# Rebalanced embedding lookup: ten one-hot tables, sixteen gathered tables in a three-tile buffer, a new step order and moved start-up copies

A Trainium2 kernel in raw Bass, reviewed for correctness before it was run.

## The reference

~~~python
import numpy as np
import jax
import jax.numpy as jnp
def _softmax(x, axis=-1):
    return jax.nn.softmax(x, axis=axis)
def _gelu(x):
    return jax.nn.gelu(x, approximate=True)
def _silu(x):
    return jax.nn.silu(x)
def _sigmoid(x):
    return jax.nn.sigmoid(x)
def _layernorm(x, axis=-1, eps=1e-05):
    m = jnp.mean(x, axis=axis, keepdims=True)
    v = jnp.var(x, axis=axis, keepdims=True)
    return (x - m) / jnp.sqrt(v + eps)
def _scatter_add(tgt, idx, src, axis=0):
    return tgt.at[idx].add(src)
def _segment_sum(src, seg, n):
    return jax.ops.segment_sum(src, seg, n)
kernel_name = 'mk_dlrm_tower_d1_rec_r8_937e51'
def setup_inputs(seed: int=0):
    np.random.seed(seed)
    _w = jnp.asarray
    def _rec_inputs():
        import jax
        import jax.numpy as jnp
        _tk = jax.random.key(seed)
        ids = jnp.stack([jax.random.randint(jax.random.fold_in(_tk, 200 + f), (512,), 0, v, jnp.int32) for f, v in enumerate([1250, 1000, 1250, 125000, 12500, 1250, 1000, 1000, 12500, 12500, 1000, 1250, 12500, 1000, 12500, 1000, 1000, 1250, 12500, 12500, 1250, 1000, 1000, 12500, 1000, 1000])], axis=1)
        tbl_0 = 0.05 * jax.random.normal(jax.random.fold_in(_tk, 500 + 0), (1250, 128), jnp.float32)
        tbl_1 = 0.05 * jax.random.normal(jax.random.fold_in(_tk, 500 + 1), (1000, 128), jnp.float32)
        tbl_2 = 0.05 * jax.random.normal(jax.random.fold_in(_tk, 500 + 2), (1250, 128), jnp.float32)
        tbl_3 = 0.05 * jax.random.normal(jax.random.fold_in(_tk, 500 + 3), (125000, 128), jnp.float32)
        tbl_4 = 0.05 * jax.random.normal(jax.random.fold_in(_tk, 500 + 4), (12500, 128), jnp.float32)
        tbl_5 = 0.05 * jax.random.normal(jax.random.fold_in(_tk, 500 + 5), (1250, 128), jnp.float32)
        tbl_6 = 0.05 * jax.random.normal(jax.random.fold_in(_tk, 500 + 6), (1000, 128), jnp.float32)
        tbl_7 = 0.05 * jax.random.normal(jax.random.fold_in(_tk, 500 + 7), (1000, 128), jnp.float32)
        tbl_8 = 0.05 * jax.random.normal(jax.random.fold_in(_tk, 500 + 8), (12500, 128), jnp.float32)
        tbl_9 = 0.05 * jax.random.normal(jax.random.fold_in(_tk, 500 + 9), (12500, 128), jnp.float32)
        tbl_10 = 0.05 * jax.random.normal(jax.random.fold_in(_tk, 500 + 10), (1000, 128), jnp.float32)
        tbl_11 = 0.05 * jax.random.normal(jax.random.fold_in(_tk, 500 + 11), (1250, 128), jnp.float32)
        tbl_12 = 0.05 * jax.random.normal(jax.random.fold_in(_tk, 500 + 12), (12500, 128), jnp.float32)
        tbl_13 = 0.05 * jax.random.normal(jax.random.fold_in(_tk, 500 + 13), (1000, 128), jnp.float32)
        tbl_14 = 0.05 * jax.random.normal(jax.random.fold_in(_tk, 500 + 14), (12500, 128), jnp.float32)
        tbl_15 = 0.05 * jax.random.normal(jax.random.fold_in(_tk, 500 + 15), (1000, 128), jnp.float32)
        tbl_16 = 0.05 * jax.random.normal(jax.random.fold_in(_tk, 500 + 16), (1000, 128), jnp.float32)
        tbl_17 = 0.05 * jax.random.normal(jax.random.fold_in(_tk, 500 + 17), (1250, 128), jnp.float32)
        tbl_18 = 0.05 * jax.random.normal(jax.random.fold_in(_tk, 500 + 18), (12500, 128), jnp.float32)
        tbl_19 = 0.05 * jax.random.normal(jax.random.fold_in(_tk, 500 + 19), (12500, 128), jnp.float32)
        tbl_20 = 0.05 * jax.random.normal(jax.random.fold_in(_tk, 500 + 20), (1250, 128), jnp.float32)
        tbl_21 = 0.05 * jax.random.normal(jax.random.fold_in(_tk, 500 + 21), (1000, 128), jnp.float32)
        tbl_22 = 0.05 * jax.random.normal(jax.random.fold_in(_tk, 500 + 22), (1000, 128), jnp.float32)
        tbl_23 = 0.05 * jax.random.normal(jax.random.fold_in(_tk, 500 + 23), (12500, 128), jnp.float32)
        tbl_24 = 0.05 * jax.random.normal(jax.random.fold_in(_tk, 500 + 24), (1000, 128), jnp.float32)
        tbl_25 = 0.05 * jax.random.normal(jax.random.fold_in(_tk, 500 + 25), (1000, 128), jnp.float32)
        _rk = jax.random.fold_in(_tk, 7)
        r_dense_features = -0.000520686 + 1.00062 * jax.random.normal(jax.random.fold_in(_rk, 101), (512, 128), jnp.float32)
        W_top1 = 0.0405887 * jax.random.normal(jax.random.fold_in(_tk, 801), (607, 512), jnp.float32)
        W_top2 = 0.0441942 * jax.random.normal(jax.random.fold_in(_tk, 802), (512, 256), jnp.float32)
        W_top3 = 0.0625 * jax.random.normal(jax.random.fold_in(_tk, 803), (256, 1), jnp.float32)
        b_top1 = jnp.zeros((512,), jnp.float32)
        b_top2 = jnp.zeros((256,), jnp.float32)
        return (r_dense_features, ids, tbl_0, tbl_1, tbl_2, tbl_3, tbl_4, tbl_5, tbl_6, tbl_7, tbl_8, tbl_9, tbl_10, tbl_11, tbl_12, tbl_13, tbl_14, tbl_15, tbl_16, tbl_17, tbl_18, tbl_19, tbl_20, tbl_21, tbl_22, tbl_23, tbl_24, tbl_25, W_top1, b_top1, W_top2, b_top2, W_top3)
    r_dense_features, ids, tbl_0, tbl_1, tbl_2, tbl_3, tbl_4, tbl_5, tbl_6, tbl_7, tbl_8, tbl_9, tbl_10, tbl_11, tbl_12, tbl_13, tbl_14, tbl_15, tbl_16, tbl_17, tbl_18, tbl_19, tbl_20, tbl_21, tbl_22, tbl_23, tbl_24, tbl_25, W_top1, b_top1, W_top2, b_top2, W_top3 = _rec_inputs()
    def _L0_rec_setup():
        import jax, jax.numpy as jnp
        import numpy as np
        NUM_SPARSE = 26
        EMBED_DIM = 128
        BATCH = 2048
        key = jax.random.key(seed)
        k1, k2 = jax.random.split(key)
        dense_features = jax.random.normal(k1, (BATCH, EMBED_DIM), dtype=jnp.float32)
        sparse_features = jax.random.normal(k2, (BATCH, NUM_SPARSE, EMBED_DIM), dtype=jnp.float32)
        return {'dense_features': dense_features, 'sparse_features': sparse_features}
    _L0_rec_all = _L0_rec_setup()
    _L0_rec_in = {k: v for k, v in _L0_rec_all.items() if k in ()}
    del _L0_rec_all
    return {'r_dense_features': r_dense_features, 'ids': ids, 'tbl_0': tbl_0, 'tbl_1': tbl_1, 'tbl_2': tbl_2, 'tbl_3': tbl_3, 'tbl_4': tbl_4, 'tbl_5': tbl_5, 'tbl_6': tbl_6, 'tbl_7': tbl_7, 'tbl_8': tbl_8, 'tbl_9': tbl_9, 'tbl_10': tbl_10, 'tbl_11': tbl_11, 'tbl_12': tbl_12, 'tbl_13': tbl_13, 'tbl_14': tbl_14, 'tbl_15': tbl_15, 'tbl_16': tbl_16, 'tbl_17': tbl_17, 'tbl_18': tbl_18, 'tbl_19': tbl_19, 'tbl_20': tbl_20, 'tbl_21': tbl_21, 'tbl_22': tbl_22, 'tbl_23': tbl_23, 'tbl_24': tbl_24, 'tbl_25': tbl_25, 'W_top1': W_top1, 'b_top1': b_top1, 'W_top2': W_top2, 'b_top2': b_top2, 'W_top3': W_top3}
def reference(r_dense_features, ids, tbl_0, tbl_1, tbl_2, tbl_3, tbl_4, tbl_5, tbl_6, tbl_7, tbl_8, tbl_9, tbl_10, tbl_11, tbl_12, tbl_13, tbl_14, tbl_15, tbl_16, tbl_17, tbl_18, tbl_19, tbl_20, tbl_21, tbl_22, tbl_23, tbl_24, tbl_25, W_top1, b_top1, W_top2, b_top2, W_top3):
    import jax
    import jax.numpy as jnp
    def _L0_rec_ref(dense_features, sparse_features):
        import jax, jax.numpy as jnp
        import numpy as np
        NUM_SPARSE = 26
        EMBED_DIM = 128
        BATCH = 2048
        F = NUM_SPARSE + 1
        combined = jnp.concatenate([dense_features[:, None, :], sparse_features], axis=1)
        interactions = jnp.einsum('bfd,bgd->bfg', combined, combined)
        iu, ju = jnp.triu_indices(F, k=1)
        interactions_flat = interactions[:, iu, ju]
        return jnp.concatenate([dense_features, interactions_flat], axis=1)
    e = jnp.stack([tbl_0[ids[:, 0]], tbl_1[ids[:, 1]], tbl_2[ids[:, 2]], tbl_3[ids[:, 3]], tbl_4[ids[:, 4]], tbl_5[ids[:, 5]], tbl_6[ids[:, 6]], tbl_7[ids[:, 7]], tbl_8[ids[:, 8]], tbl_9[ids[:, 9]], tbl_10[ids[:, 10]], tbl_11[ids[:, 11]], tbl_12[ids[:, 12]], tbl_13[ids[:, 13]], tbl_14[ids[:, 14]], tbl_15[ids[:, 15]], tbl_16[ids[:, 16]], tbl_17[ids[:, 17]], tbl_18[ids[:, 18]], tbl_19[ids[:, 19]], tbl_20[ids[:, 20]], tbl_21[ids[:, 21]], tbl_22[ids[:, 22]], tbl_23[ids[:, 23]], tbl_24[ids[:, 24]], tbl_25[ids[:, 25]]], axis=1)
    z = _L0_rec_ref(r_dense_features, e)
    z = z.reshape(z.shape[0], -1)
    h = jnp.concatenate([z, r_dense_features], axis=1)
    h = jnp.maximum(h @ W_top1 + b_top1, 0.0)
    h = jnp.maximum(h @ W_top2 + b_top2, 0.0)
    y = h @ W_top3
    return y
_drawn_inputs = setup_inputs
def setup_inputs(seed=0):
    import zlib
    import numpy as np
    out = dict(_drawn_inputs(seed))
    spreads = {'b_top1': (0.0, 0.1), 'b_top2': (0.0, 0.1)}
    factors = {}
    for name, (base, spread) in spreads.items():
        noise = np.random.default_rng([zlib.crc32(name.encode()), seed]).standard_normal(out[name].shape)
        drawn = base * np.exp(spread * noise) if base else spread * noise
        out[name] = jnp.asarray(drawn.astype(out[name].dtype))
    for name, factor in factors.items():
        out[name] = (out[name] * factor).astype(out[name].dtype)
    return out
~~~

## The kernel before

This version passed the check below.

~~~python
from contextlib import ExitStack
import numpy as np
import concourse.bass as bass
from concourse import mybir
ALU = mybir.AluOpType
ACT = mybir.ActivationFunctionType
F32 = mybir.dt.float32
F32R = mybir.dt.float32r
I32 = mybir.dt.int32
U32 = mybir.dt.uint32
P = 128
BATCH, DIM, TABLES = 512, 128, 26
TILES = BATCH // P
FEATURES = TABLES + 1
H1, H2 = 512, 256
ROWS = [1250, 1000, 1250, 125000, 12500, 1250, 1000, 1000, 12500, 12500, 1000, 1250, 12500,
        1000, 12500, 1000, 1000, 1250, 12500, 12500, 1250, 1000, 1000, 12500, 1000, 1000]
ONEHOT = [1, 6, 7, 10, 13, 15, 16, 21, 22, 24, 25]
GATHERED = [t for t in range(TABLES) if t not in ONEHOT]
NOH, NG = len(ONEHOT), len(GATHERED)
CHUNKS = 8
PADDED_ROWS = P * CHUNKS
PARTS = 2
SLOT_FEATURE = [0] + [1 + t for t in ONEHOT] + [1 + t for t in GATHERED]
SLOTS = 32
REACH = FEATURES // 2
VECTORS = REACH + 1
QUADS = P // 4
UNITS = [(0, 8, 0), (8, 8, 1), (16, 8, 0), (24, 8, 1)]
REGION_BANKS = [2, 2]
BLOCKS = 4
CLASSES = -(-VECTORS // BLOCKS)
SCALAR_MOVES = (2, 3)
GROUP = 4
GROUPS = [list(range(g, min(g + GROUP, NG))) for g in range(0, NG, GROUP)]
RING = 4
GROUP_BEHIND = {1: 1, 3: 1, 4: 1, 6: 1, 7: 1, 9: 1, 10: 1}
LANDED_BEFORE_NEXT = (0, 1, 2, 3)
WARM_UP = 24
HALVES = 2
SPREAD_REGION = {"vector": 0, "scalar": 1}
SCALAR_CHUNKS = 1
FILL = 30
def class_vectors(k):
    return min(BLOCKS, VECTORS - BLOCKS * k)
def block_partitions(r):
    return 32 * sum(class_vectors(k) > r for k in range(CLASSES))
def plan_steps():
    groups = [("group", t, g) for t in range(TILES) for g in range(len(GROUPS))]
    def take(t, n):
        out = [x for x in groups[:n] if x[1] <= t]
        del groups[:len(out)]
        return out
    def front(i):
        return [("cast", i, 0)] if i < NOH else []
    def rest(i):
        return [("bcast", i), ("mark", i, 0), ("cast", i, 1), ("mark", i, 1)] if i < NOH else []
    steps = front(0) + rest(0) + front(1) + rest(1)
    for i in range(NOH):
        steps += front(i + 2) + [("onehot", i)] + rest(i + 2)
        if i == 0:
            steps.append(("dense",))
        steps += take(TILES, GROUP_BEHIND.get(i, 0))
    def grams(t):
        return take(t, len(GROUPS)) + [("gram", t, u) for u in range(len(UNITS))]
    def layers(t):
        return [("layer1", t, 0), ("layer1", t, 1), ("layer2", t)]
    steps += grams(0) + grams(1) + layers(0) + layers(1)
    steps += grams(2) + layers(2) + grams(3) + layers(3)
    return steps + [("turn",)]
STEPS = plan_steps()
def plan_ring():
    number, emptied_by = {}, {}
    for s in STEPS:
        if s[0] not in ("bcast", "cast", "mark", "gram"):
            number[s] = len(number)
            emptied_by[s] = "scalar"
            if s[0] == "layer2" or (s[0] == "layer1" and s[2] == 1) or (s[0] == "group" and s[1] > 1 and s[2] % 2):
                emptied_by[s] = "vector"
    return number, emptied_by
USE, EMPTIED_BY = plan_ring()
USES = sorted(USE, key=USE.get)
def emptied(engine, last_use):
    return sum(EMPTIED_BY[s] == engine for s in USES[:last_use + 1])
def build(nc, dense, ids_cols, ids_rows, tables, w_pairs, w_dense_a, w_dense_b, b1, w2, b2, w3, out):
    ctx = ExitStack()
    with ctx:
        def sb(name, shape, dt=F32):
            return ctx.enter_context(nc.sbuf_tensor(name, shape, dt))
        def sem(name):
            return ctx.enter_context(nc.semaphore(name))
        idx = sb("idx", [P, TILES * TABLES], I32)
        ids_in = sb("ids_in", [NOH, BATCH], I32)
        ids_r = sb("ids_r", [NOH, BATCH], F32R)
        pick = sb("pick", [NOH, NOH], F32R)
        row = sb("row", [P, CHUNKS])
        minus_row = sb("minus_row", [P, CHUNKS])
        ident = sb("ident", [P, P])
        dense_sb = sb("dense_sb", [P, TILES, DIM])
        gath = sb("gath", [P, 2, NG, DIM])
        xT = sb("xT", [P, TILES, QUADS, 4, SLOTS])
        table = sb("table", [P, 3, CHUNKS * DIM])
        parts = sb("parts", [P, 2, PARTS, CHUNKS * DIM], F32R)
        distance = sb("distance", [P, 2, BATCH])
        onehot = sb("onehot", [P, 2, CHUNKS, BATCH], F32R)
        overlaid = sb("overlaid", [P, REACH], I32)
        stage = sb("stage", [P, 2, 4, VECTORS, QUADS])
        pairs = sb("pairs", [P, 2, BLOCKS, P])
        wp = sb("wp", [P, BLOCKS, H1])
        wd = sb("wd", [P, 3, H1])
        denseT = sb("denseT", [P, BATCH])
        b1_sb = sb("b1_sb", [P, H1 // P])
        w2_sb = sb("w2_sb", [P, H1 // P, H2])
        b2_bc = sb("b2_bc", [P, H2])
        w3_bc = sb("w3_bc", [P, H2])
        h1T = sb("h1T", [P, 2, H1 // P, P])
        h2 = sb("h2", [P, H2])
        h2w = sb("h2w", [P, H2])
        y = sb("y", [P, TILES])
        y_rows = sb("y_rows", [TILES, P])
        bank = [ctx.enter_context(nc.psum_tensor(f"bank{i}", [P, 512], F32)) for i in range(RING)]
        gram = [ctx.enter_context(nc.psum_tensor(f"gram{i}", [P, 4 * banks, P], F32))
                for i, banks in enumerate(REGION_BANKS)]
        idx_loaded = sem("idx_loaded")
        ids_loaded = sem("ids_loaded")
        ids_rounded = sem("ids_rounded")
        pick_ready = sem("pick_ready")
        bcast_full = sem("bcast_full")
        table_loaded = [sem(f"table_loaded{i}") for i in range(NOH)]
        dense_loaded = sem("dense_loaded")
        wd_loaded = sem("wd_loaded")
        wp_loaded = sem("wp_loaded")
        b1_loaded = sem("b1_loaded")
        w2_loaded = sem("w2_loaded")
        b2_loaded = sem("b2_loaded")
        w3_loaded = sem("w3_loaded")
        rows_in = [[sem(f"rows_in{p}_{g}") for g in range(len(GROUPS))] for p in range(2)]
        ident_zeroed = sem("ident_zeroed")
        ident_ready = sem("ident_ready")
        row_ready = sem("row_ready")
        minus_row_ready = sem("minus_row_ready")
        pads_zeroed = sem("pads_zeroed")
        wd_summed = sem("wd_summed")
        distance_ready = sem("distance_ready")
        onehots_ready = {"scalar": sem("onehots_by_scalar"), "vector": sem("onehots_by_vector")}
        high_ready = sem("high_ready")
        parts_ready = sem("parts_ready")
        half_used = sem("half_used")
        bank_full = sem("bank_full")
        freed = {"scalar": sem("freed_by_scalar"), "vector": sem("freed_by_vector")}
        gram_full = sem("gram_full")
        base_copied = sem("base_copied")
        mask_filled = sem("mask_filled")
        mask_ready = sem("mask_ready")
        staged = sem("staged")
        moved = {"scalar": sem("moved_by_scalar"), "vector": sem("moved_by_vector")}
        denseT_copied = sem("denseT_copied")
        h2_biased = sem("h2_biased")
        y_ready = sem("y_ready")
        y_turned = sem("y_turned")
        y_stored = sem("y_stored")
        block = ctx.enter_context(nc.Block())
        @block.sync
        def _(sp):
            sp.dma_start(idx[:], ids_cols).then_inc(idx_loaded, 16)
            def load_table(i):
                if i >= 3:
                    sp.wait_ge(parts_ready, HALVES * (i - 2))
                sp.dma_start(table[:, i % 3, :], tables[ONEHOT[i]].rearrange("(p c) d -> p (c d)", c=CHUNKS)
                             ).then_inc(table_loaded[i], 16)
            load_table(0)
            load_table(1)
            sp.dma_start(dense_sb[:], dense).then_inc(dense_loaded, 16)
            load_table(2)
            sp.dma_start(wd[:, 0, :], w_dense_a).then_inc(wd_loaded, 16)
            sp.dma_start(wd[:, 1, :], w_dense_b).then_inc(wd_loaded, 16)
            for i in range(3, NOH):
                load_table(i)
            full = sum(block_partitions(r) == P for r in range(BLOCKS))
            last = block_partitions(BLOCKS - 1)
            sp.dma_start(wp[:, 0:full, :], w_pairs[:, 0:full, :]).then_inc(wp_loaded, 16)
            sp.dma_start(wp[0:last, full:BLOCKS, :], w_pairs[0:last, full:BLOCKS, :]).then_inc(wp_loaded, 16)
            sp.dma_start(b1_sb[:], b1).then_inc(b1_loaded, 16)
            sp.dma_start(w2_sb[:], w2).then_inc(w2_loaded, 16)
            sp.dma_start(b2_bc[:], b2.broadcast_to([P, H2])).then_inc(b2_loaded, 16)
            sp.dma_start(w3_bc[:], w3.broadcast_to([P, H2])).then_inc(w3_loaded, 16)
            sp.wait_ge(y_turned, 1)
            sp.dma_start(out.rearrange("(t p) o -> t (p o)", t=TILES), y_rows[:]).then_inc(y_stored, 16)
            sp.wait_ge(y_stored, 16)
        @block.gpsimd
        def _(pool):
            nc.gpsimd.memset(ident[:], 0.0).then_inc(ident_zeroed, 1)
            pool.wait_ge(ident_zeroed, 1)
            nc.gpsimd.affine_select(out=ident[:], in_=ident[:], compare_op=ALU.not_equal, fill=1.0, base=0,
                                    pattern=[[-1, P]], channel_multiplier=1).then_inc(ident_ready, 1)
            nc.gpsimd.iota(row[:], [[1, CHUNKS]], base=0, channel_multiplier=CHUNKS,
                           allow_small_or_imprecise_dtypes=True).then_inc(row_ready, 1)
            nc.gpsimd.iota(minus_row[:], [[-1, CHUNKS]], base=0, channel_multiplier=-CHUNKS,
                           allow_small_or_imprecise_dtypes=True).then_inc(minus_row_ready, 1)
            mask = overlaid[0:32, :]
            nc.gpsimd.memset(mask, 1).then_inc(mask_filled, 1)
            pool.wait_ge(mask_filled, 1)
            nc.gpsimd.affine_select(out=mask, in_=mask, compare_op=ALU.is_gt, fill=0.0, base=0,
                                    pattern=[[-1, REACH]], channel_multiplier=1).then_inc(mask_filled, 1)
            pool.wait_ge(mask_filled, 2)
            nc.gpsimd.affine_select(out=mask, in_=mask, compare_op=ALU.is_ge, fill=0.0, base=REACH,
                                    pattern=[[1, REACH]], channel_multiplier=-1).then_inc(mask_filled, 1)
            pool.wait_ge(idx_loaded, 16)
            for t in range(TILES):
                for g, group in enumerate(GROUPS):
                    if t >= 2:
                        pool.wait_ge(bank_full, USE[("group", t - 2, g)] + 1)
                    for s in group:
                        nc.gpsimd.indirect_dma_start(
                            gath[:, t % 2, s, :], None, tables[GATHERED[s]],
                            bass.IndirectOffsetOnAxis(
                                idx[:, t * TABLES + GATHERED[s]:t * TABLES + GATHERED[s] + 1].bitcast(U32), 0),
                        ).then_inc(rows_in[t % 2][g], 16)
                    if g in LANDED_BEFORE_NEXT:
                        pool.wait_ge(rows_in[t % 2][g], 16 * len(group) * (t // 2 + 1))
        def unit_columns(s, first, n):
            _, t, u = s
            first_quad, quads, region = UNITS[u]
            return (stage[:, t % 2, :, 0:n, first_quad:first_quad + quads],
                    gram[region][:, 0:quads, 0:4 * FEATURES].rearrange("p q (j c) -> p j c q", j=4)[:, :, first:first + n, :])
        def bcast_bank(i, engine):
            n = BATCH // P
            return gram[SPREAD_REGION[engine]][:, i % 2 * n:i % 2 * n + n, :].rearrange("p a b -> p (a b)")
        def half_chunks(half):
            n = CHUNKS // HALVES
            chunks = list(range(half * n, half * n + n))
            return chunks[:n - SCALAR_CHUNKS], chunks[n - SCALAR_CHUNKS:]
        def half_columns(half):
            n = CHUNKS * DIM // HALVES
            return slice(half * n, half * n + n)
        def moves(t, classes):
            for k in classes:
                for j in range(4):
                    n = class_vectors(k)
                    yield (pairs[32 * k:32 * k + 32, t % 2, 0:n, QUADS * j:QUADS * j + QUADS],
                           stage[32 * j:32 * j + 32, t % 2, j, BLOCKS * k:BLOCKS * k + n, :])
        def feature_bank(s):
            src = bank[USE[s] % RING]
            if s[0] == "dense":
                return (xT[:, :, :, :, 0].rearrange("p t q j -> p t j q"),
                        src[:].rearrange("p (t j q) -> p t j q", t=TILES, j=4))
            if s[0] == "onehot":
                return (xT[:, :, :, :, 1 + s[1]].rearrange("p t q j -> p t j q"),
                        src[:].rearrange("p (t j q) -> p t j q", t=TILES, j=4))
            _, t, g = s
            s0, n = 1 + NOH + GROUPS[g][0], len(GROUPS[g])
            return (xT[:, t, :, :, s0:s0 + n].rearrange("p q j s -> p s j q"),
                    src[:, 0:n * P].rearrange("p (s j q) -> p s j q", s=n, j=4))
        def hidden(s):
            _, t, half = s
            for n in range(H1 // P // HALVES):
                c = half * (H1 // P // HALVES) + n
                yield h1T[:, t % 2, c, :], bank[USE[s] % RING][:, n * P:(n + 1) * P], b1_sb[:, c:c + 1]
        @block.scalar
        def _(act):
            act.dma_start(ids_in[:], ids_rows).then_inc(ids_loaded, 16)
            act.wait_ge(ident_ready, 1)
            nc.scalar.copy(pick[:], ident[0:NOH, 0:NOH]).then_inc(pick_ready, 1)
            act.wait_ge(ids_loaded, 16)
            nc.scalar.copy(ids_r[:], ids_in[:]).then_inc(ids_rounded, 1)
            act.wait_ge(minus_row_ready, 1)
            for s in STEPS:
                if s in USE and EMPTIED_BY[s] == "scalar":
                    act.wait_ge(bank_full, USE[s] + 1)
                if s[0] == "cast":
                    _, i, half = s
                    act.wait_ge(table_loaded[i], 16)
                    if i >= 2:
                        if half == 0:
                            act.wait_ge(half_used, i - 1)
                        else:
                            act.wait_ge(bank_full, USE[("onehot", i - 2)] + 1)
                    c = half_columns(half)
                    nc.scalar.copy(parts[:, i % 2, 0, c], table[:, i % 3, c]).then_inc(high_ready, 1)
                elif s[0] == "mark":
                    _, i, half = s
                    if half == 0:
                        act.wait_ge(bcast_full, i + 1)
                    for k, c in enumerate(half_chunks(half)[1]):
                        n = (HALVES * i + half) * SCALAR_CHUNKS + k
                        if n >= 2:
                            act.wait_ge(onehots_ready["scalar"], n - 1)
                        nc.scalar.activation(distance[:, n % 2, :], bcast_bank(i, "scalar"), ACT.Abs,
                                             bias=minus_row[:, c:c + 1]).then_inc(distance_ready, 1)
                        act.wait_ge(distance_ready, n + 1)
                        nc.scalar.activation(onehot[:, i % 2, c, :], distance[:, n % 2, :], ACT.Relu, bias=1.0,
                                             scale=-1.0).then_inc(onehots_ready["scalar"], 1)
                elif s[0] == "gram":
                    n = len(UNITS) * s[1] + s[2]
                    act.wait_ge(gram_full, n + 1)
                    t, u = s[1:]
                    if t >= 2 and u == 0:
                        act.wait_ge(moved["vector"], t - 1)
                    dst, src = unit_columns(s, REACH, VECTORS)
                    nc.scalar.copy(dst, src).then_inc(base_copied, 1)
                    if u == len(UNITS) - 1:
                        if t >= 2:
                            act.wait_ge(bank_full, USE[("layer1", t - 2, 1)] + 1)
                        act.wait_ge(staged, n + 1)
                        for dst, src in moves(t, SCALAR_MOVES):
                            last = nc.scalar.copy(dst, src)
                        last.then_inc(moved["scalar"], 1)
                elif s[0] == "layer1" and EMPTIED_BY[s] == "scalar":
                    if s == ("layer1", 0, 0):
                        act.wait_ge(b1_loaded, 16)
                    if s[1] >= 2:
                        act.wait_ge(bank_full, USE[("layer2", s[1] - 2)] + 1)
                    for dst, src, bias in hidden(s):
                        last = nc.scalar.activation(dst, src, ACT.Relu, bias=bias)
                    last.then_inc(freed["scalar"], 1)
                elif s[0] == "turn":
                    nc.scalar.copy(y_rows[:], bank[USE[s] % RING][0:TILES, 0:P]).then_inc(y_turned, 1)
                elif s in USE and EMPTIED_BY[s] == "scalar":
                    if s[0] == "dense":
                        nc.scalar.copy(denseT[:], bank[USE[s] % RING][:]).then_inc(denseT_copied, 1)
                    dst, src = feature_bank(s)
                    nc.scalar.copy(dst, src).then_inc(freed["scalar"], 1)
        @block.vector
        def _(dve):
            nc.vector.memset(xT[:, :, :, :, FEATURES:SLOTS], 0.0).then_inc(pads_zeroed, 1)
            dve.wait_ge(row_ready, 1)
            dve.wait_ge(mask_filled, 3)
            for j in range(1, 4):
                nc.vector.tensor_copy(overlaid[32 * j:32 * j + 32, :], overlaid[0:32, :]).then_inc(mask_ready, 1)
            for s in STEPS:
                if s in USE and EMPTIED_BY[s] == "vector":
                    dve.wait_ge(bank_full, USE[s] + 1)
                if s[0] == "cast":
                    _, i, half = s
                    dve.wait_ge(high_ready, HALVES * i + half + 1)
                    c = half_columns(half)
                    nc.vector.tensor_tensor(parts[:, i % 2, 1, c], table[:, i % 3, c],
                                            parts[:, i % 2, 0, c].bitcast(F32), ALU.subtract).then_inc(parts_ready, 1)
                elif s[0] == "mark":
                    _, i, half = s
                    if half == 0:
                        dve.wait_ge(bcast_full, i + 1)
                    for c in half_chunks(half)[0]:
                        last = nc.vector.tensor_scalar(onehot[:, i % 2, c, :], bcast_bank(i, "vector"),
                                                       row[:, c:c + 1], None, ALU.is_equal)
                    last.then_inc(onehots_ready["vector"], 1)
                elif s[0] == "gram":
                    n = len(UNITS) * s[1] + s[2]
                    if n == 0:
                        dve.wait_ge(mask_ready, 3)
                    t, u = s[1:]
                    dve.wait_ge(base_copied, n + 1)
                    dst, src = unit_columns(s, 0, REACH)
                    mask = overlaid[:].unsqueeze(1).unsqueeze(3).broadcast_to([P, 4, REACH, UNITS[u][1]])
                    nc.vector.copy_predicated(dst, mask, src).then_inc(staged, 1)
                    if u == len(UNITS) - 1:
                        if t >= 2:
                            dve.wait_ge(bank_full, USE[("layer1", t - 2, 1)] + 1)
                        dve.wait_ge(staged, n + 1)
                        for dst, src in moves(t, [k for k in range(CLASSES) if k not in SCALAR_MOVES]):
                            last = nc.vector.tensor_copy(dst, src)
                        last.then_inc(moved["vector"], 1)
                elif s[0] == "layer1" and EMPTIED_BY[s] == "vector":
                    if s == ("layer1", 0, 1):
                        dve.wait_ge(b1_loaded, 16)
                    if s[1] >= 2:
                        dve.wait_ge(bank_full, USE[("layer2", s[1] - 2)] + 1)
                    for dst, src, bias in hidden(s):
                        last = nc.vector.tensor_scalar(dst, src, bias, 0.0, ALU.add, ALU.max)
                    last.then_inc(freed["vector"], 1)
                elif s[0] == "layer2":
                    t = s[1]
                    if t == 0:
                        dve.wait_ge(b2_loaded, 16)
                        dve.wait_ge(w3_loaded, 16)
                    else:
                        dve.wait_ge(y_ready, t)
                    nc.vector.tensor_tensor(h2[:], bank[USE[s] % RING][:, 0:H2], b2_bc[:], ALU.add
                                            ).then_inc(freed["vector"], 1)
                    dve.wait_ge(freed["vector"], emptied("vector", USE[s]))
                    nc.vector.scalar_tensor_tensor(out=h2w[:], in0=h2[:], scalar=0.0, in1=w3_bc[:], op0=ALU.max,
                                                   op1=ALU.mult, accum_out=y[:, t:t + 1]).then_inc(y_ready, 1)
                elif s in USE and EMPTIED_BY[s] == "vector":
                    dst, src = feature_bank(s)
                    nc.vector.tensor_copy(dst, src).then_inc(freed["vector"], 1)
                if s == ("dense",):
                    dve.wait_ge(wd_loaded, 32)
                    nc.vector.tensor_tensor(wd[:, 2, :], wd[:, 0, :], wd[:, 1, :], ALU.add).then_inc(wd_summed, 1)
        @block.tensor
        def _(pe):
            def wait_emptied(last_use):
                for engine in freed:
                    if emptied(engine, last_use):
                        pe.wait_ge(freed[engine], emptied(engine, last_use))
            pe.wait_ge(ident_ready, 1)
            for _ in range(WARM_UP):
                nc.tensor.transpose(bank[0][:, 0:P], ident[:], ident[:])
            for s in STEPS:
                if s in USE:
                    dst = bank[USE[s] % RING]
                    if USE[s] >= RING:
                        wait_emptied(USE[s] - RING)
                if s[0] == "bcast":
                    i = s[1]
                    if i == 0:
                        pe.wait_ge(pick_ready, 1)
                        pe.wait_ge(ids_rounded, 1)
                    for engine in SPREAD_REGION:
                        last = nc.tensor.matmul(bcast_bank(i, engine), pick[:, i:i + 1].broadcast_to([NOH, P]),
                                                ids_r[:], start=True, stop=True)
                    last.then_inc(bcast_full, 1)
                if s[0] == "dense":
                    pe.wait_ge(dense_loaded, 16)
                    for t in range(TILES):
                        last = nc.tensor.transpose(dst[:, t * P:(t + 1) * P], dense_sb[:, t, :], ident[:])
                    last.then_inc(bank_full, 1)
                elif s[0] == "onehot":
                    i = s[1]
                    for c in range(CHUNKS):
                        if c % (CHUNKS // HALVES) == 0:
                            half = HALVES * i + c // (CHUNKS // HALVES)
                            pe.wait_ge(onehots_ready["scalar"], SCALAR_CHUNKS * (half + 1))
                            pe.wait_ge(onehots_ready["vector"], half + 1)
                            pe.wait_ge(parts_ready, half + 1)
                        for part in range(PARTS):
                            last = nc.tensor.matmul(dst[:], parts[:, i % 2, part, c * DIM:(c + 1) * DIM],
                                                    onehot[:, i % 2, c, :],
                                                    start=(c == 0 and part == 0),
                                                    stop=(c == CHUNKS - 1 and part == PARTS - 1))
                        if c == CHUNKS // HALVES - 1:
                            last.then_inc(half_used, 1)
                    last.then_inc(bank_full, 1)
                elif s[0] == "group":
                    _, t, g = s
                    pe.wait_ge(rows_in[t % 2][g], 16 * len(GROUPS[g]) * (t // 2 + 1))
                    for n, slot in enumerate(GROUPS[g]):
                        last = nc.tensor.transpose(dst[:, n * P:(n + 1) * P], gath[:, t % 2, slot, :], ident[:])
                    last.then_inc(bank_full, 1)
                elif s[0] == "gram":
                    _, t, u = s
                    n = len(UNITS) * t + u
                    if n == 0:
                        pe.wait_ge(pads_zeroed, 1)
                    if u == 0:
                        wait_emptied(max(USE[x] for x in USE if x[0] in ("dense", "onehot") or
                                         (x[0] == "group" and x[1] == t)))
                    first_quad, quads, region = UNITS[u]
                    earlier = [m for m in range(n) if UNITS[m % len(UNITS)][2] == region]
                    if earlier:
                        pe.wait_ge(staged, earlier[-1] + 1)
                    for q in range(quads):
                        quad = xT[:, t, first_quad + q, :, :]
                        last = nc.tensor.matmul(gram[region][:, q, 0:4 * FEATURES], quad, quad[:, :, 0:FEATURES],
                                                start=True, stop=True)
                    last.then_inc(gram_full, 1)
                elif s[0] == "layer1":
                    _, t, half = s
                    if t == 0:
                        pe.wait_ge(wd_summed, 1)
                        pe.wait_ge(denseT_copied, 1)
                        pe.wait_ge(wp_loaded, 32)
                    if (t, half) == (TILES - 1, 0):
                        for _ in range(FILL):
                            nc.tensor.transpose(dst[:, 0:P], ident[:], ident[:])
                    for engine in moved:
                        pe.wait_ge(moved[engine], t + 1)
                    for n in range(H1 // P // HALVES):
                        h = slice((half * (H1 // P // HALVES) + n) * P, (half * (H1 // P // HALVES) + n + 1) * P)
                        to = dst[:, n * P:(n + 1) * P]
                        nc.tensor.matmul(to, wd[:, 2, h], denseT[:, t * P:(t + 1) * P], start=True, stop=False)
                        for r in range(BLOCKS):
                            k = block_partitions(r)
                            last = nc.tensor.matmul(to, wp[0:k, r, h], pairs[0:k, t % 2, r, :],
                                                    start=False, stop=(r == BLOCKS - 1))
                    last.then_inc(bank_full, 1)
                elif s[0] == "layer2":
                    t = s[1]
                    if t == 0:
                        pe.wait_ge(w2_loaded, 16)
                    for c in range(H1 // P):
                        if c % (H1 // P // HALVES) == 0:
                            half = ("layer1", t, c // (H1 // P // HALVES))
                            pe.wait_ge(freed[EMPTIED_BY[half]], emptied(EMPTIED_BY[half], USE[half]))
                        last = nc.tensor.matmul(dst[:, 0:H2], h1T[:, t % 2, c, :], w2_sb[:, c, :],
                                                start=(c == 0), stop=(c == H1 // P - 1))
                    last.then_inc(bank_full, 1)
                elif s[0] == "turn":
                    pe.wait_ge(y_ready, TILES)
                    nc.tensor.matmul(dst[0:TILES, 0:P], y[:], ident[:], start=True, stop=True).then_inc(bank_full, 1)
def pair_rows():
    first = np.cumsum([0] + [FEATURES - 1 - f for f in range(FEATURES - 1)])
    rows = np.full((P, BLOCKS), -1)
    for m in range(VECTORS):
        for slot in range(FEATURES):
            column = m if m < slot <= m + REACH and m < REACH else m + REACH
            if (slot - column) % FEATURES in range(1, REACH + 1):
                lo, hi = sorted((SLOT_FEATURE[slot], SLOT_FEATURE[column]))
                rows[32 * (m // BLOCKS) + slot, m % BLOCKS] = DIM + first[lo] + hi - lo - 1
    assert sorted(rows[rows >= 0]) == list(range(DIM, DIM + FEATURES * REACH))
    return rows
def kernel(**inputs):
    import concourse.bacc as bacc
    from concourse.bass_utils import run_bass_kernel_spmd
    w1 = np.asarray(inputs["W_top1"])
    ids = np.asarray(inputs["ids"])
    rows = pair_rows()
    w_pairs = np.zeros((P, BLOCKS, H1), w1.dtype)
    w_pairs[rows >= 0] = w1[rows[rows >= 0]]
    arrays = {
        "dense": np.asarray(inputs["r_dense_features"]).reshape(TILES, P, DIM).transpose(1, 0, 2),
        "ids_cols": ids.reshape(TILES, P, TABLES).transpose(1, 0, 2).reshape(P, TILES * TABLES),
        "ids_rows": ids.T[ONEHOT],
        **{f"tbl_{t}": np.asarray(inputs[f"tbl_{t}"]) for t in GATHERED},
        **{f"tbl_{t}": np.pad(np.asarray(inputs[f"tbl_{t}"]), ((0, PADDED_ROWS - ROWS[t]), (0, 0))) for t in ONEHOT},
        "w_pairs": w_pairs,
        "w_dense_a": w1[:DIM],
        "w_dense_b": w1[-DIM:],
        "b1": np.asarray(inputs["b_top1"]).reshape(H1 // P, P).T,
        "w2": np.asarray(inputs["W_top2"]).reshape(H1 // P, P, H2).transpose(1, 0, 2),
        "b2": np.asarray(inputs["b_top2"]).reshape(1, H2),
        "w3": np.asarray(inputs["W_top3"]).reshape(1, H2),
    }
    arrays = {f"in_{k}": np.ascontiguousarray(v) for k, v in arrays.items()}
    nc = bacc.Bacc("TRN2", target_bir_lowering=False, num_devices=1)
    aps = {k[3:]: nc.dram_tensor(k, v.shape, mybir.dt.from_np(v.dtype), kind="ExternalInput").ap()
           for k, v in arrays.items()}
    out = nc.dram_tensor("out", (BATCH, 1), F32, kind="ExternalOutput").ap()
    build(nc, aps["dense"], aps["ids_cols"], aps["ids_rows"], [aps[f"tbl_{t}"] for t in range(TABLES)],
          aps["w_pairs"], aps["w_dense_a"], aps["w_dense_b"], aps["b1"], aps["w2"], aps["b2"], aps["w3"], out)
    return run_bass_kernel_spmd(nc, [arrays], core_ids=[0]).results[0]["out"]
~~~

## The change

The change moves table 25 from the one-hot matmul path to the indirect gathers, giving ten one-hot tables and four full groups of four gathered ones. The gather buffer grows to three batch tiles. Each group gets its own pair of semaphores, so the queue can start the next group while the last row set of the current one is still landing. The id and selector casts move from the scalar to the vector engine, and the first broadcast is issued before the first cast. The later transposes and dense layers are interleaved more finely so that the tensor engine waits less.

~~~diff
--- before.py
+++ after.py
@@ -14,9 +14,9 @@
 FEATURES = TABLES + 1
 H1, H2 = 512, 256
 ROWS = [1250, 1000, 1250, 125000, 12500, 1250, 1000, 1000, 12500, 12500, 1000, 1250, 12500,
         1000, 12500, 1000, 1000, 1250, 12500, 12500, 1250, 1000, 1000, 12500, 1000, 1000]
-ONEHOT = [1, 6, 7, 10, 13, 15, 16, 21, 22, 24, 25]
+ONEHOT = [1, 6, 7, 10, 13, 15, 16, 21, 22, 24]
 GATHERED = [t for t in range(TABLES) if t not in ONEHOT]
 NOH, NG = len(ONEHOT), len(GATHERED)
 CHUNKS = 8
 PADDED_ROWS = P * CHUNKS
@@ -33,15 +33,15 @@
 SCALAR_MOVES = (2, 3)
 GROUP = 4
 GROUPS = [list(range(g, min(g + GROUP, NG))) for g in range(0, NG, GROUP)]
 RING = 4
-GROUP_BEHIND = {1: 1, 3: 1, 4: 1, 6: 1, 7: 1, 9: 1, 10: 1}
-LANDED_BEFORE_NEXT = (0, 1, 2, 3)
-WARM_UP = 24
+GROUP_BEHIND = {1: 1, 2: 1, 3: 1, 4: 1, 6: 1, 7: 1, 8: 1, 9: 1}
+WARM_UP = 9
 HALVES = 2
 SPREAD_REGION = {"vector": 0, "scalar": 1}
 SCALAR_CHUNKS = 1
-FILL = 30
+FILL = 10
+GATHER_TILES = 3
 def class_vectors(k):
     return min(BLOCKS, VECTORS - BLOCKS * k)
 def block_partitions(r):
     return 32 * sum(class_vectors(k) > r for k in range(CLASSES))
@@ -54,20 +54,23 @@
     def front(i):
         return [("cast", i, 0)] if i < NOH else []
     def rest(i):
         return [("bcast", i), ("mark", i, 0), ("cast", i, 1), ("mark", i, 1)] if i < NOH else []
-    steps = front(0) + rest(0) + front(1) + rest(1)
+    steps = [("bcast", 0), ("mark", 0, 0), ("cast", 0, 0), ("mark", 0, 1), ("cast", 0, 1)]
+    steps += front(1) + rest(1)
     for i in range(NOH):
         steps += front(i + 2) + [("onehot", i)] + rest(i + 2)
         if i == 0:
             steps.append(("dense",))
         steps += take(TILES, GROUP_BEHIND.get(i, 0))
     def grams(t):
-        return take(t, len(GROUPS)) + [("gram", t, u) for u in range(len(UNITS))]
-    def layers(t):
-        return [("layer1", t, 0), ("layer1", t, 1), ("layer2", t)]
-    steps += grams(0) + grams(1) + layers(0) + layers(1)
-    steps += grams(2) + layers(2) + grams(3) + layers(3)
+        return [("gram", t, u) for u in range(len(UNITS))]
+    def layer1(t):
+        return [("layer1", t, 0), ("layer1", t, 1)]
+    steps += take(1, 2 * len(GROUPS)) + grams(0) + grams(1)
+    steps += layer1(0) + take(2, 4) + [("layer2", 0)] + grams(2)
+    steps += take(3, 2) + layer1(1) + take(3, 1) + [("layer2", 1)] + take(3, 1) + grams(3)
+    steps += layer1(2) + [("layer1", 3, 0), ("layer2", 2), ("layer1", 3, 1), ("layer2", 3)]
     return steps + [("turn",)]
 STEPS = plan_steps()
 def plan_ring():
     number, emptied_by = {}, {}
@@ -96,9 +99,9 @@
         row = sb("row", [P, CHUNKS])
         minus_row = sb("minus_row", [P, CHUNKS])
         ident = sb("ident", [P, P])
         dense_sb = sb("dense_sb", [P, TILES, DIM])
-        gath = sb("gath", [P, 2, NG, DIM])
+        gath = sb("gath", [P, GATHER_TILES, NG, DIM])
         xT = sb("xT", [P, TILES, QUADS, 4, SLOTS])
         table = sb("table", [P, 3, CHUNKS * DIM])
         parts = sb("parts", [P, 2, PARTS, CHUNKS * DIM], F32R)
         distance = sb("distance", [P, 2, BATCH])
@@ -133,9 +136,10 @@
         b1_loaded = sem("b1_loaded")
         w2_loaded = sem("w2_loaded")
         b2_loaded = sem("b2_loaded")
         w3_loaded = sem("w3_loaded")
-        rows_in = [[sem(f"rows_in{p}_{g}") for g in range(len(GROUPS))] for p in range(2)]
+        rows_in = [[sem(f"rows_in{p}_{g}") for g in range(len(GROUPS))] for p in range(TILES)]
+        last_row_in = [[sem(f"last_row_in{p}_{g}") for g in range(len(GROUPS))] for p in range(TILES)]
         ident_zeroed = sem("ident_zeroed")
         ident_ready = sem("ident_ready")
         row_ready = sem("row_ready")
         minus_row_ready = sem("minus_row_ready")
@@ -207,18 +211,18 @@
                                     pattern=[[1, REACH]], channel_multiplier=-1).then_inc(mask_filled, 1)
             pool.wait_ge(idx_loaded, 16)
             for t in range(TILES):
                 for g, group in enumerate(GROUPS):
-                    if t >= 2:
-                        pool.wait_ge(bank_full, USE[("group", t - 2, g)] + 1)
+                    if t >= GATHER_TILES:
+                        pool.wait_ge(bank_full, USE[("group", t - GATHER_TILES, g)] + 1)
                     for s in group:
+                        landed = last_row_in if s == group[-1] else rows_in
                         nc.gpsimd.indirect_dma_start(
-                            gath[:, t % 2, s, :], None, tables[GATHERED[s]],
+                            gath[:, t % GATHER_TILES, s, :], None, tables[GATHERED[s]],
                             bass.IndirectOffsetOnAxis(
                                 idx[:, t * TABLES + GATHERED[s]:t * TABLES + GATHERED[s] + 1].bitcast(U32), 0),
-                        ).then_inc(rows_in[t % 2][g], 16)
-                    if g in LANDED_BEFORE_NEXT:
-                        pool.wait_ge(rows_in[t % 2][g], 16 * len(group) * (t // 2 + 1))
+                        ).then_inc(landed[t][g], 16)
+                    pool.wait_ge(rows_in[t][g], 16 * (len(group) - 1))
         def unit_columns(s, first, n):
             _, t, u = s
             first_quad, quads, region = UNITS[u]
             return (stage[:, t % 2, :, 0:n, first_quad:first_quad + quads],
@@ -258,12 +262,8 @@
                 yield h1T[:, t % 2, c, :], bank[USE[s] % RING][:, n * P:(n + 1) * P], b1_sb[:, c:c + 1]
         @block.scalar
         def _(act):
             act.dma_start(ids_in[:], ids_rows).then_inc(ids_loaded, 16)
-            act.wait_ge(ident_ready, 1)
-            nc.scalar.copy(pick[:], ident[0:NOH, 0:NOH]).then_inc(pick_ready, 1)
-            act.wait_ge(ids_loaded, 16)
-            nc.scalar.copy(ids_r[:], ids_in[:]).then_inc(ids_rounded, 1)
             act.wait_ge(minus_row_ready, 1)
             for s in STEPS:
                 if s in USE and EMPTIED_BY[s] == "scalar":
                     act.wait_ge(bank_full, USE[s] + 1)
@@ -321,9 +321,14 @@
                     dst, src = feature_bank(s)
                     nc.scalar.copy(dst, src).then_inc(freed["scalar"], 1)
         @block.vector
         def _(dve):
-            nc.vector.memset(xT[:, :, :, :, FEATURES:SLOTS], 0.0).then_inc(pads_zeroed, 1)
+            dve.wait_ge(ident_ready, 1)
+            nc.vector.tensor_copy(pick[:], ident[0:NOH, 0:NOH]).then_inc(pick_ready, 1)
+            nc.vector.memset(xT[:, 0, :, :, FEATURES:SLOTS], 0.0).then_inc(pads_zeroed, 1)
+            dve.wait_ge(ids_loaded, 16)
+            nc.vector.tensor_copy(ids_r[:], ids_in[:]).then_inc(ids_rounded, 1)
+            nc.vector.memset(xT[:, 1:TILES, :, :, FEATURES:SLOTS], 0.0).then_inc(pads_zeroed, 1)
             dve.wait_ge(row_ready, 1)
             dve.wait_ge(mask_filled, 3)
             for j in range(1, 4):
                 nc.vector.tensor_copy(overlaid[32 * j:32 * j + 32, :], overlaid[0:32, :]).then_inc(mask_ready, 1)
@@ -408,8 +413,11 @@
                     for engine in SPREAD_REGION:
                         last = nc.tensor.matmul(bcast_bank(i, engine), pick[:, i:i + 1].broadcast_to([NOH, P]),
                                                 ids_r[:], start=True, stop=True)
                     last.then_inc(bcast_full, 1)
+                    if i == 0:
+                        for _ in range(FILL):
+                            nc.tensor.transpose(bank[0][:, 0:P], ident[:], ident[:])
                 if s[0] == "dense":
                     pe.wait_ge(dense_loaded, 16)
                     for t in range(TILES):
                         last = nc.tensor.transpose(dst[:, t * P:(t + 1) * P], dense_sb[:, t, :], ident[:])
@@ -431,17 +439,18 @@
                             last.then_inc(half_used, 1)
                     last.then_inc(bank_full, 1)
                 elif s[0] == "group":
                     _, t, g = s
-                    pe.wait_ge(rows_in[t % 2][g], 16 * len(GROUPS[g]) * (t // 2 + 1))
+                    pe.wait_ge(rows_in[t][g], 16 * (len(GROUPS[g]) - 1))
+                    pe.wait_ge(last_row_in[t][g], 16)
                     for n, slot in enumerate(GROUPS[g]):
-                        last = nc.tensor.transpose(dst[:, n * P:(n + 1) * P], gath[:, t % 2, slot, :], ident[:])
+                        last = nc.tensor.transpose(dst[:, n * P:(n + 1) * P], gath[:, t % GATHER_TILES, slot, :], ident[:])
                     last.then_inc(bank_full, 1)
                 elif s[0] == "gram":
                     _, t, u = s
                     n = len(UNITS) * t + u
                     if n == 0:
-                        pe.wait_ge(pads_zeroed, 1)
+                        pe.wait_ge(pads_zeroed, 2)
                     if u == 0:
                         wait_emptied(max(USE[x] for x in USE if x[0] in ("dense", "onehot") or
                                          (x[0] == "group" and x[1] == t)))
                     first_quad, quads, region = UNITS[u]
@@ -458,11 +467,8 @@
                     if t == 0:
                         pe.wait_ge(wd_summed, 1)
                         pe.wait_ge(denseT_copied, 1)
                         pe.wait_ge(wp_loaded, 32)
-                    if (t, half) == (TILES - 1, 0):
-                        for _ in range(FILL):
-                            nc.tensor.transpose(dst[:, 0:P], ident[:], ident[:])
                     for engine in moved:
                         pe.wait_ge(moved[engine], t + 1)
                     for n in range(H1 // P // HALVES):
                         h = slice((half * (H1 // P // HALVES) + n) * P, (half * (H1 // P // HALVES) + n + 1) * P)
~~~

## The check

The check is the build for the chip, then a run in the instruction-level simulator with its race detector on. The run must end, and the outputs must be finite and agree with the reference within bounds. The ways it can end:

A. it passes
B. a data race: two accesses to the same memory (SBUF, PSUM or DRAM) that nothing orders, a PSUM bank conflict among them
C. a semaphore race: a wait that different increments can meet, or an increment or clear that is not ordered with a wait and can change what the wait sees
D. deadlock or hang: instructions wait on each other for ever, whether the build finds the cycle, the simulator stops, or the run times out
E. NaN or inf turns up in an output or on the way
F. wrong values: finite, but they differ from the reference by more than the check allows
G. a read of memory that was never written or still holds another tile's data, or an access out of bounds
H. the build refuses the kernel: no space, an operand or instruction that the hardware rules do not allow, or a check of the builder such as low-precision accumulation
I. the chip stops the program with an error

## The review, before the run

**Step plan.** `NG` is 16, so `GROUPS` holds four groups of four. `GROUP_BEHIND` has eight entries, which consume the groups of tiles 0 and 1. `take(1, 8)` then returns an empty list. `take(2, 4)`, `take(3, 2)`, `take(3, 1)` and `take(3, 1)` consume the rest. `USE` runs from 0 to 39: groups (0,g) are 3, 5, 7, 9; onehot 9 is 17; group (1,3) is 18; layer1(0,·) 19 and 20; groups (2,·) 21 to 24; layer2(0) 25; group (3,3) 32; turn 39. Every numbered step increments `bank_full` once, in that order.

**Gather buffer.** Tile 3 rewrites `gath[:, 0]`. Pool first waits on `USE[("group", t - GATHER_TILES, g)] + 1`, which is 4, 6, 8 and 10. Those counts follow the tile 0 transposes, which had waited for their own rows. Tiles 0 to 2 use distinct slots.

**Row semaphores.** Three DMAs raise `rows_in[t][g]` to exactly 48 and one raises `last_row_in[t][g]` to 16. PE waits for both. Each semaphore belongs to one (t, g), so a later gather cannot fill an earlier count. Pool's 48 needs all three DMAs.

**Start-up on the vector engine.** `pick` follows `ident_ready`, `ids_r` follows `ids_loaded`, and PE waits on `pick_ready` and `ids_rounded`. None of vector's waits before the steps depends on PE. The pad memset is split in two and PE waits for `pads_zeroed` 2. Ids below 1000 and the 0/1 selector are small exact values.

**First broadcast.** The order is mark(0,0), cast(0,0), mark(0,1), cast(0,1). `high_ready`, `parts_ready`, `distance_ready` and both `onehots_ready` counts still rise in (i, half) order. The fill transposes write `bank[0]` on PE before onehot 0, whose first matmul has `start=True`. No other engine reads that bank before `bank_full` 1, and `last` is not reassigned by the fill.

**Broadcast banks.** bcast i+2 reuses bank i%2 only after onehot i has waited for both engines' marks of i.

**Ring counts.** Scalar empties 0–19, 21, 23, 26, 28, 30, 33, 35 and 39. Vector empties 20, 22, 24, 25, 27, 29, 31, 32, 34, 36, 37 and 38. Gram 2 waits for 22 scalar and 3 vector releases; gram 3 waits for 25 and 8. Layer2(3) needs 27 and 11, and vector reaches 11 at layer1(3,1). Layer2(2)'s self-wait is 10, which vector has just produced.

**Deadlock.** Cast(i+2,0) waits for half of onehot i, which needs only earlier casts, marks and releases. Gram 2 and gram 3 moves wait for layer1(0,1) and layer1(1,1), which come earlier in the new order. Layer1(2) and layer1(3) write `h1T` after layer2(0) and layer2(1), also earlier. Turn needs `y_ready` 4, raised by layer2(3).

**Stage and pairs.** The guards `moved["vector"] >= t - 1` and `USE[("layer1", t - 2, 1)] + 1` are unchanged and still match the two-deep buffers.

**Layout.** Group slots start at 11 + 4g and end at 26, so slots 0 to 26 are all written and 27 to 31 zeroed. `SLOT_FEATURE` and `pair_rows` derive from the lists, and the assert covers all 351 pairs. Table 25 goes unpadded to the gather; the ten one-hot tables are padded from 1000 to 1024 rows.

**Space, the least trusted place.** `gath` grows from 15360 to 24576 bytes per partition. The largest others are `xT` 65536, `onehot` 32768, `parts` 16384, `stage` 14336 and `table` 12288. All tensors sum to 210524 bytes. The Trainium skill's SBUF page leaves about 208 KiB, 212992 bytes, after the descriptor scratch. About 2.4 KB remains for alignment and constants, which is tight but enough. The kernel declares about 81 semaphores against the 256 on the core, of which some are reserved. PSUM stays at eight banks.

**In-flight gathers.** Dropping the wait on the last row set lets about five gathers overlap instead of four. The destinations are disjoint, so this affects pacing only.

Chances: A 0.91, B 0.02, C 0.015, D 0.015, E 0.005, F 0.01, G 0.005, H 0.015, I 0.005.

Forecast: A

## The result

The version passed the check. It also gave the right result on a Trainium2 chip.

## An earlier try

An earlier version of this change failed with a semaphore race:

~~~text
SemaphoreRace: Pool (I-111) waits for semaphore $122 rows_in0_0 >= 48, which can be met by Pool (I-99) (incremented it to 16), Pool (I-102) (incremented it to 32), Pool (I-105) (incremented it to 48) and also by Pool (I-102) (incremented it to 32), Pool (I-105) (incremented it to 48), Pool (I-108) (incremented it to 64): on hardware the wait may pass after either.
~~~

From that version to this one:

~~~diff
--- before.py
+++ after.py
@@ -35,7 +35,6 @@
 GROUPS = [list(range(g, min(g + GROUP, NG))) for g in range(0, NG, GROUP)]
 RING = 4
 GROUP_BEHIND = {1: 1, 2: 1, 3: 1, 4: 1, 6: 1, 7: 1, 8: 1, 9: 1}
-LANDED_BEFORE_NEXT = 3
 WARM_UP = 9
 HALVES = 2
 SPREAD_REGION = {"vector": 0, "scalar": 1}
@@ -139,6 +138,7 @@
         b2_loaded = sem("b2_loaded")
         w3_loaded = sem("w3_loaded")
         rows_in = [[sem(f"rows_in{p}_{g}") for g in range(len(GROUPS))] for p in range(TILES)]
+        last_row_in = [[sem(f"last_row_in{p}_{g}") for g in range(len(GROUPS))] for p in range(TILES)]
         ident_zeroed = sem("ident_zeroed")
         ident_ready = sem("ident_ready")
         row_ready = sem("row_ready")
@@ -215,12 +215,13 @@
                     if t >= GATHER_TILES:
                         pool.wait_ge(bank_full, USE[("group", t - GATHER_TILES, g)] + 1)
                     for s in group:
+                        landed = last_row_in if s == group[-1] else rows_in
                         nc.gpsimd.indirect_dma_start(
                             gath[:, t % GATHER_TILES, s, :], None, tables[GATHERED[s]],
                             bass.IndirectOffsetOnAxis(
                                 idx[:, t * TABLES + GATHERED[s]:t * TABLES + GATHERED[s] + 1].bitcast(U32), 0),
-                        ).then_inc(rows_in[t][g], 16)
-                    pool.wait_ge(rows_in[t][g], 16 * LANDED_BEFORE_NEXT)
+                        ).then_inc(landed[t][g], 16)
+                    pool.wait_ge(rows_in[t][g], 16 * (len(group) - 1))
         def unit_columns(s, first, n):
             _, t, u = s
             first_quad, quads, region = UNITS[u]
@@ -439,7 +440,8 @@
                     last.then_inc(bank_full, 1)
                 elif s[0] == "group":
                     _, t, g = s
-                    pe.wait_ge(rows_in[t][g], 16 * len(GROUPS[g]))
+                    pe.wait_ge(rows_in[t][g], 16 * (len(GROUPS[g]) - 1))
+                    pe.wait_ge(last_row_in[t][g], 16)
                     for n, slot in enumerate(GROUPS[g]):
                         last = nc.tensor.transpose(dst[:, n * P:(n + 1) * P], gath[:, t % GATHER_TILES, slot, :], ident[:])
                     last.then_inc(bank_full, 1)
~~~

## Which parts matter

Each of these was run through the same check:

- the change without its part at lines 325 to 412 (from `nc.vector.memset(xT[:, :, :, :, FEATURES:SLOTS], 0.0).then_inc(pads_ze`) of the kernel before: deadlocked ("DeadlockException: Deadlock detected! / simulate(): machine quiescent with 24 timeline(s) still parked — deadlock: /   core 0 I-255: parked on SemWait { wait: SyncWait { sync_type: semaphore, id: 166, ant_name: Some("bank_full"), wait_mode: sem_ge_imm, wait_value: Some(4), wait_reg: None }, receive_overhead_ns: 8 }")
- the change without its part at lines 435 to 464 (from `pe.wait_ge(rows_in[t % 2][g], 16 * len(GROUPS[g]) * (t // 2 + 1))`) of the kernel before: deadlocked ("DeadlockException: Deadlock detected! / simulate(): machine quiescent with 26 timeline(s) still parked — deadlock: /   core 0 I-255: parked on SemWait { wait: SyncWait { sync_type: semaphore, id: 166, ant_name: Some("bank_full"), wait_mode: sem_ge_imm, wait_value: Some(4), wait_reg: None }, receive_overhead_ns: 8 }")

## Why

**The row semaphores, decided by the earlier try.** In the earlier version all four gathers of a group raised one `rows_in[t][g]`, and Pool waited for `16 * LANDED_BEFORE_NEXT`, which is 48 of 64. The tool named the fault for `rows_in0_0`: the 48 "can be met by" the gathers that raise it to 16, 32 and 48, "and also by" those that raise it to 32, 48 and 64. Any three of the four landings satisfied the wait.

The Trainium skill's page "DMA: Bandwidth & Descriptors" gives the hardware side. A DMA's increments arrive piecewise from engines that finish independently, so a partial count on a shared semaphore does not say which transfer landed.

The passing version sends the last gather elsewhere with `landed = last_row_in if s == group[-1] else rows_in`. With four slots per group, three DMAs raise `rows_in[t][g]` to exactly 48 and one raises `last_row_in[t][g]` to exactly 16. Each wait equals its semaphore's total, so only one set of increments meets it. In both versions PE waits for all four gathers before it transposes; Pool's wait only paces the next group.

**The two halves of that split must move together.** In PE code order, onehot 0, dense and onehot 1 are uses 0, 1 and 2, and group (0,0) is use 3. With the part at lines 435 to 464 left out, PE at group (0,0) waits for `rows_in[0][0]` to reach 16·4 = 64, while only three DMAs feed it and it stops at 48. `bank_full` then stays at 3. In Pool's code the tile 3 wait on `USE[("group", t - GATHER_TILES, g)] + 1`, which is 4, comes after the gathers of tiles 0 to 2. It waits for PE's group (0,0), and a parked wait for `bank_full` 4 is what the tool shows. Scalar also waits for 4 before it empties use 3.

**The moved casts.** The change removes scalar's copies into `pick` and `ids_r` and puts them in the vector block, before its steps. PE's first step is bcast 0, with `pe.wait_ge(pick_ready, 1)`. With the part at lines 325 to 412 left out, no instruction increments `pick_ready`, so PE stops at bcast 0 and `bank_full` stays at 0. Scalar stops at its first mark on `bcast_full`, so by the code the parked wait for 4 is Pool's at tile 3. The printed line shows only a downstream waiter; the root follows from the code.

**The gather buffer.** `gath[:, t % GATHER_TILES, ...]` is reused only by tile 3. Its waits of 4, 6, 8 and 10 follow the tile 0 transposes, which follow all their rows. Waiting for a smaller count, or not at all, would leave the rewrite unordered with PE's reads (not run).

**Space.** The tensors sum to 210524 bytes per partition, and the build accepted them. A fourth gather tile would add 8192 bytes and exceed the review's 212992 (not run).

**Not settled.** Each left-out part bundles several edits. Neither run isolates the split pad memset with `pads_zeroed` 2, the relocated fill transposes or the new step order. Those rest on the code and on the whole version passing.

## On a chip

The version gave the right result on a Trainium2 chip, so what stays open is other timing. The Trainium skill's page "Debugging Trainium Hangs" lists too many descriptors on the Pool queue as a cause of hangs, and the code now lets gathers queue more deeply; nothing shown measures that margin or repeats the chip run.

## The review in hindsight

The forecast was right. The step that decided it was counting each row semaphore's total against its waits: "Three DMAs raise `rows_in[t][g]` to exactly 48 and one raises `last_row_in[t][g]` to 16. PE waits for both." The earlier try failed at just this point, with 48 waited for out of 64. The start-up paragraph matters too: it paired `pick_ready` and `ids_rounded` with their new owner, and the run without that part deadlocked.

The review has the line "Dropping the wait on the last row set lets about five gathers overlap instead of four." Pool never waits on `last_row_in`, so the last gather of a group may still be in flight together with the next group's gathers. The conclusion drawn there, that destinations are disjoint, still holds.

The review also gave its least trust to space. The sum was correct and the build accepted it, but the earlier try shows the row semaphores were a fragile place too: a slightly different arrangement was refused.

## What to carry to other kernels

When several DMAs that may be in flight together raise one semaphore, compare every wait with the total those DMAs can add: a wait for part of the total can be met by more than one set of landings, even if it only paces the issuer. To wait for some of the transfers, give them their own semaphore and change every consumer's count in the same edit. When work moves between engines, check that each semaphore it raised still has an incrementer, and trace a deadlock back from the printed wait, which may be only a downstream one.
